# A change to a kernel

A Trainium2 kernel in Tile for eight cores. Each change is traced through the code before it is run; then its result is given, and at the end why.

## The reference

~~~python
import numpy as np
import jax
import jax.numpy as jnp
def _softmax(x, axis=-1):
    return jax.nn.softmax(x, axis=axis)
def _gelu(x):
    return jax.nn.gelu(x, approximate=True)
def _silu(x):
    return jax.nn.silu(x)
def _sigmoid(x):
    return jax.nn.sigmoid(x)
def _layernorm(x, axis=-1, eps=1e-05):
    m = jnp.mean(x, axis=axis, keepdims=True)
    v = jnp.var(x, axis=axis, keepdims=True)
    return (x - m) / jnp.sqrt(v + eps)
def _scatter_add(tgt, idx, src, axis=0):
    return tgt.at[idx].add(src)
def _segment_sum(src, seg, n):
    return jax.ops.segment_sum(src, seg, n)
kernel_name = 'mk_adaln_ffn_d1_seqx_r8_a5725b'
def setup_float32(seed: int=0):
    np.random.seed(seed)
    _w = jnp.asarray
    def _rec_inputs():
        import jax
        import jax.numpy as jnp
        _rk = jax.random.key(0)
        x = -0.000125 + 0.9999 * jax.random.normal(jax.random.fold_in(_rk, 1), (32, 128, 128), jnp.float32)
        _lenS = 128 - jax.random.randint(jax.random.fold_in(_rk, 7), (32,), 0, max(1, 128 // 4) + 1, jnp.int32)
        _lenS2 = 128 - jax.random.randint(jax.random.fold_in(_rk, 8), (32,), 0, max(1, 128 // 4) + 1, jnp.int32)
        cond_1024 = -0.00493535 + 1.00056 * jax.random.normal(jax.random.fold_in(_rk, 11), (32, 128), jnp.float32)
        return (x, cond_1024)
    x, cond_1024 = _rec_inputs()
    def _L0_cond_setup():
        import jax, jax.numpy as jnp
        import numpy as np
        import math
        N, T, D, H = (64, 64, 128, 128)
        key = jax.random.key(0)
        k1, k2, k3, k4 = jax.random.split(key, 4)
        x = jax.random.normal(k1, (N, T, D), dtype=jnp.float32)
        h0 = jax.random.normal(k2, (N, H), dtype=jnp.float32)
        Wx = jax.random.normal(k3, (D, 4 * H), dtype=jnp.float32) / math.sqrt(D)
        Wh = jax.random.normal(k4, (H, 4 * H), dtype=jnp.float32) / math.sqrt(H)
        b = jnp.zeros((4 * H,), dtype=jnp.float32)
        return {'x': x, 'h0': h0, 'Wx': Wx, 'Wh': Wh, 'b': b}
    _L0_cond_all = _L0_cond_setup()
    _L0_cond_in = {k: v for k, v in _L0_cond_all.items() if k in ('Wx', 'Wh', 'b')}
    del _L0_cond_all
    def _L0_ffn_setup():
        import jax, jax.numpy as jnp
        import numpy as np
        D, H, O, E, TOPK = (128, 512, 128, 8, 2)
        B, S = (4, 128)
        key = jax.random.key(0)
        ks = jax.random.split(key, 12)
        std = 0.02
        return {'hidden_states': jax.random.normal(ks[0], (B, S, D), dtype=jnp.float32), 'norm_weight': jnp.ones((D,), dtype=jnp.float32), 'router_w': jax.random.normal(ks[1], (E, D), dtype=jnp.float32) * std, 'sw1': jax.random.normal(ks[2], (D, H), dtype=jnp.float32) * (1.0 / np.sqrt(D)), 'sb1': jnp.zeros((H,), dtype=jnp.float32), 'sw2': jax.random.normal(ks[3], (H, O), dtype=jnp.float32) * (1.0 / np.sqrt(H)), 'sb2': jnp.zeros((O,), dtype=jnp.float32), 'ew1': jax.random.normal(ks[4], (E, D, H), dtype=jnp.float32) * (1.0 / np.sqrt(D)), 'eb1': jnp.zeros((E, H), dtype=jnp.float32), 'ew2': jax.random.normal(ks[5], (E, H, O), dtype=jnp.float32) * (1.0 / np.sqrt(H)), 'eb2': jnp.zeros((E, O), dtype=jnp.float32)}
    _L0_ffn_all = _L0_ffn_setup()
    _L0_ffn_in = {k: v for k, v in _L0_ffn_all.items() if k in ('norm_weight', 'router_w', 'sw1', 'sb1', 'sw2', 'sb2', 'ew1', 'eb1', 'ew2', 'eb2')}
    del _L0_ffn_all
    return {'x': x, 'cond_1024': cond_1024, 'L0_cond_Wx': _L0_cond_in['Wx'], 'L0_cond_Wh': _L0_cond_in['Wh'], 'L0_cond_b': _L0_cond_in['b'], 'L0_ffn_norm_weight': _L0_ffn_in['norm_weight'], 'L0_ffn_router_w': _L0_ffn_in['router_w'], 'L0_ffn_sw1': _L0_ffn_in['sw1'], 'L0_ffn_sb1': _L0_ffn_in['sb1'], 'L0_ffn_sw2': _L0_ffn_in['sw2'], 'L0_ffn_sb2': _L0_ffn_in['sb2'], 'L0_ffn_ew1': _L0_ffn_in['ew1'], 'L0_ffn_eb1': _L0_ffn_in['eb1'], 'L0_ffn_ew2': _L0_ffn_in['ew2'], 'L0_ffn_eb2': _L0_ffn_in['eb2']}
def reference_float32(x, cond_1024, L0_cond_Wx, L0_cond_Wh, L0_cond_b, L0_ffn_norm_weight, L0_ffn_router_w, L0_ffn_sw1, L0_ffn_sb1, L0_ffn_sw2, L0_ffn_sb2, L0_ffn_ew1, L0_ffn_eb1, L0_ffn_ew2, L0_ffn_eb2):
    import jax
    import jax.numpy as jnp
    def _L0_cond_ref(x, h0, Wx, Wh, b):
        import jax, jax.numpy as jnp
        import numpy as np
        import math
        N, T, D, H = (64, 64, 128, 128)
        Hdim = h0.shape[1]
        c0 = jnp.zeros_like(h0)
        xW = jnp.einsum('ntd,dk->tnk', x, Wx) + b
        def step(carry, xw_t):
            prev_h, prev_c = carry
            a = xw_t + prev_h @ Wh
            i = jax.nn.sigmoid(a[:, :Hdim])
            f = jax.nn.sigmoid(a[:, Hdim:2 * Hdim])
            o = jax.nn.sigmoid(a[:, 2 * Hdim:3 * Hdim])
            g = jnp.tanh(a[:, 3 * Hdim:])
            next_c = f * prev_c + i * g
            next_h = o * jnp.tanh(next_c)
            return ((next_h, next_c), next_h)
        _, hs = jax.lax.scan(step, (h0, c0), xW)
        return jnp.transpose(hs, (1, 0, 2))
    def _L0_ffn_ref(hidden_states, norm_weight, router_w, sw1, sb1, sw2, sb2, ew1, eb1, ew2, eb2):
        import jax, jax.numpy as jnp
        import numpy as np
        D, H, O, E, TOPK = (128, 512, 128, 8, 2)
        B, S = (4, 128)
        b, s, d = hidden_states.shape
        var = jnp.mean(jnp.square(hidden_states), axis=-1, keepdims=True)
        normed = hidden_states * jax.lax.rsqrt(var + 1e-08) * norm_weight
        shared = jnp.maximum(normed @ sw1 + sb1, 0.0) @ sw2 + sb2
        flat = normed.reshape(-1, d)
        T = flat.shape[0]
        probs = jax.nn.sigmoid(flat @ router_w.T)
        scores, idx = jax.lax.top_k(probs, TOPK)
        w = scores / (jnp.sum(scores, axis=-1, keepdims=True) + 1e-06)
        comb = jnp.zeros((T, E), dtype=flat.dtype)
        comb = comb.at[jnp.arange(T)[:, None], idx].add(w)
        h = jnp.maximum(jnp.einsum('td,edh->teh', flat, ew1) + eb1[None, :, :], 0.0)
        eo = jnp.einsum('teh,eho->teo', h, ew2) + eb2[None, :, :]
        routed = jnp.einsum('teo,te->to', eo, comb)
        return shared + routed.reshape(b, s, -1)
    x = x + _L0_ffn_ref(_L0_cond_ref(x, cond_1024, L0_cond_Wx, L0_cond_Wh, L0_cond_b), L0_ffn_norm_weight, L0_ffn_router_w, L0_ffn_sw1, L0_ffn_sb1, L0_ffn_sw2, L0_ffn_sb2, L0_ffn_ew1, L0_ffn_eb1, L0_ffn_ew2, L0_ffn_eb2)
    return x
_drawn_inputs = setup_float32
def setup_float32(seed=0):
    import zlib
    import numpy as np
    out = dict(_drawn_inputs(seed))
    spreads = {'L0_cond_b': (0.0, 0.1),
     'L0_ffn_norm_weight': (1.0, 0.2),
     'L0_ffn_sb1': (0.0, 0.1),
     'L0_ffn_sb2': (0.0, 0.1),
     'L0_ffn_eb1': (0.0, 0.1),
     'L0_ffn_eb2': (0.0, 0.1)}
    factors = {}
    for name, (base, spread) in spreads.items():
        noise = np.random.default_rng([zlib.crc32(name.encode()), seed]).standard_normal(out[name].shape)
        drawn = base * np.exp(spread * noise) if base else spread * noise
        out[name] = jnp.asarray(drawn.astype(out[name].dtype))
    for name, factor in factors.items():
        out[name] = (out[name] * factor).astype(out[name].dtype)
    return out
def setup_inputs():
    return {k: jnp.asarray(v).astype(jnp.bfloat16) for k, v in setup_float32(0).items()}
def reference(**inputs):
    out = reference_float32(**{k: v.astype(jnp.float32) for k, v in inputs.items()})
    return jax.tree.map(lambda v: v.astype(jnp.bfloat16), out)
~~~

## The kernel

This version passes the check below. Lines that stand in the diff are not repeated here, as marked.

~~~python
import numpy as np
import ml_dtypes
import concourse.bass as bass
from concourse import mybir
from concourse.kernels.custom_comms.mesh import tile_mesh_allgather_device
ACT = mybir.ActivationFunctionType
# ... lines 7 to 18 stand in the diff
def kernel(tc, ins, outs):
    nc = tc.nc
    x, out = ins["x"], outs[0]
# ... lines 22 to 54 stand in the diff
        w2 = cp.tile([128, E + 1, C, D], BF16, name="w2")
        sp.dma_start(out=w2[:, 0:E], in_=ins["L0_ffn_ew2"][:, :, :].rearrange("e (p c) o -> p e c o", c=C))
        sp.dma_start(out=w2[:, E], in_=ins["L0_ffn_sw2"][:, :].rearrange("(p c) o -> p c o", c=C))
        b1b = cp.tile([128, E + 1, C], BF16, name="b1b")
        sp.dma_start(out=b1b[:, 0:E], in_=ins["L0_ffn_eb1"][:, :].rearrange("e (p c) -> p e c", c=C))
        sp.dma_start(out=b1b[:, E], in_=ins["L0_ffn_sb1"][:].rearrange("(p c) -> p c", c=C))
        b2 = cp.tile([E + 1, D], BF16, name="b2")
        sp.dma_start(out=b2[0:E, :], in_=ins["L0_ffn_eb2"][:, :])
        sp.dma_start(out=b2[E:E + 1, :], in_=ins["L0_ffn_sb2"][:].rearrange("(a o) -> a o", a=1))
        rw = cp.tile([E, D], BF16, name="rw")
# ... lines 65 to 112 stand in the diff
                if i >= len(blocks):
                    return []
                s0, n = GROUPS[g]
                R = n * B
                k0, m = blocks[i]
                bank = pg.tile([128, 4, KB, R], F32, name=f"bank{g}")
                banks[g, i] = bank
# ... lines 120 to 140 stand in the diff
            for i, (k0, m) in enumerate(blocks):
                todo = [xpart(g, i + 1) for g in range(len(GROUPS))]
# ... lines 143 to 251 stand in the diff
                lo = W - 1 + L
                hf = hnat[g][:, :, lo:lo + L * (n - 1) + 1:L]
                nxt = [(s0, n - 1, hsave[g][:, :, 1:n], csave[g][:, :, 1:n], 0)]
                if g + 1 < len(GROUPS):
                    nxt.append((s0 + n - 1, 1, hsave[g + 1][:, :, 0:1], csave[g + 1][:, :, 0:1], n - 1))
                for d0, m, hs, cs, o0 in nxt:
                    pool.tensor_tensor(diff[:, 0, :, d0:d0 + m], hf[:, :, o0:o0 + m], hs, ALU.subtract)
                    pool.tensor_tensor(diff[:, 1, :, d0:d0 + m], cfin[g][:, :, o0:o0 + m], cs, ALU.subtract)
            dfl = diff[:].rearrange("p a b s -> p (a b s)")
            good = cp.tile([128, 2 * B * NB], BF16, name="good")
            pool.tensor_tensor(dfl, dfl, dfl, ALU.mult)
            pool.tensor_scalar(good[:], dfl, TOL * TOL, None, ALU.is_le)
            cnt = pm.tile([1, 2 * B * NB], F32, name="cnt", tag="m")
            pe.matmul(cnt[:], ones[:, 0:1], good[:], start=True, stop=True)
            tot = cp.tile([1, 1], F32, name="tot")
# ... lines 267 to 296 stand in the diff
~~~

## The check

Each version is built for the chip and then run in the instruction-level simulator with its race detector on. The run must end, and the outputs must be finite and agree with the reference within bounds. A version can fail by a data race, a semaphore race, a deadlock, NaN or inf, wrong values, a read of memory that it has not written, or a refusal by the build. The simulator fills memory that was never written with NaN and refuses most reads of bytes that still belong to an earlier tile. Tile gives a tile its slot at its first write; tiles of one tag take their slots in the order in which the code first writes them, while other ready work may be reordered; a deadlock over slots is found when the kernel is built. The race detector takes semaphore waits and drains, with what follows from them, as order. Queue order serves between TensorE's matmuls and transposes, except in the row-tile case below; on another engine it does not order a compute instruction's write after an earlier compute instruction's read, whatever the distance. It also counts as data races, when nothing orders them, two engines on one PSUM bank and 32-partition quadrant, reads included; two matmuls from different row tiles of one tiling mode into one bank and quadrant; and two Pool instructions in which different Q7 cores both read or both write the same 16 partitions, the cores being counted from each operand's start partition. A wait on an engine's compute instruction covers its earlier compute instructions. Most reads of SBUF or PSUM bytes last written under another tensor's name are refused, padding included.

## Change 1, to the kernel above

~~~diff
--- before.py
+++ after.py
@@ -7,12 +7,13 @@
 ALU = mybir.AluOpType
 F32, BF16, F16, I32 = mybir.dt.float32, mybir.dt.bfloat16, mybir.dt.float16, mybir.dt.int32
 B, T = 4, 128
-W, L, S = 24, 4, 26
-GROUPS = [(0, 9), (9, 9), (18, 8)]
+W, L, S = 24, 8, 13
+GROUPS = [(0, 5), (5, 4), (9, 4)]
 N = W + L
 TP = W + L * S
-TOL = 2.0 ** -8
+TOL = 2.0 ** -9
 E, H, D, C = 8, 512, 128, 4
+J = 4
 def input_shard_spec():
     cores = ("core_a", "core_b", "hbm")
     return {"x": (cores, None, None), "cond_1024": (cores, None)}
@@ -22,33 +23,33 @@
     pe, act, dve, pool, sp = nc.tensor, nc.scalar, nc.vector, nc.gpsimd, nc.sync
     with tc.sbuf_pool(name="const", bufs=1) as cp, \
             tc.sbuf_pool(name="work", bufs=3) as wp, \
-            tc.sbuf_pool(name="h1p", bufs=3) as hp:
+            tc.sbuf_pool(name="h1p", bufs=3) as hp, \
+            tc.psum_pool(name="pm", bufs=2) as pm:
         act.preload_act_table_set("sigmoid_and_others")
-        xN = cp.tile([128, B, D], BF16, name="xN")
-        sp.dma_start(out=xN[:], in_=x[:, :, :].rearrange("b t d -> t b d"))
+        xr = cp.tile([128, J, D], BF16, name="xr")
+        sp.dma_start(out=xr[:].rearrange("p j d -> p (j d)"),
+                     in_=x[:, :, :].flatten().rearrange("(p f) -> p f", p=128))
+        wx = cp.tile([128, 512], BF16, name="wx")
+        act.dma_start(out=wx[:], in_=ins["L0_cond_Wx"][:, :])
         ident_d = nc.inline_tensor(np.eye(128, dtype=ml_dtypes.bfloat16), name="ident")
         ident = cp.tile([128, 128], BF16, name="identity")
         sp.dma_start(out=ident[:], in_=ident_d[:, :])
-        wx = cp.tile([128, 512], BF16, name="wx")
-        act.dma_start(out=wx[:], in_=ins["L0_cond_Wx"][:, :])
         wh = cp.tile([128, 512], BF16, name="wh")
         act.dma_start(out=wh[:], in_=ins["L0_cond_Wh"][:, :])
         RM = max(n for _, n in GROUPS) * B
         KB = 512 // (4 * RM)
         selv = np.zeros((4, 4, KB * RM), np.float32)
-        selv[0, 0] = 0.5
-        selv[1, 1] = 0.5
-        selv[2, 3] = 0.5
-        selv[3, 2] = 1.0
+        for row, slot in enumerate((0, 1, 3, 2)):
+            selv[row, slot] = 1.0
         sel_d = nc.inline_tensor(selv.reshape(4, -1).astype(ml_dtypes.bfloat16), name="sel")
         sel = cp.tile([128, 4, KB, RM], BF16, name="sel_t")
         brow = cp.tile([128, 128], BF16, name="brow")
         pool.memset(sel[:], 0.0)
         pool.memset(brow[:], 0.0)
         sp.dma_start(out=sel[0:4].rearrange("p g k r -> p (g k r)"), in_=sel_d[:, :])
-        sp.dma_start(out=brow[0:4, :], in_=ins["L0_cond_b"][:].rearrange("(g d) -> g d", g=4))
+        act.dma_start(out=brow[0:4, :], in_=ins["L0_cond_b"][:].rearrange("(g d) -> g d", g=4))
         cond = cp.tile([B, D], BF16, name="cond")
-        act.dma_start(out=cond[:], in_=ins["cond_1024"][:, :])
+        sp.dma_start(out=cond[:], in_=ins["cond_1024"][:, :])
         w1 = cp.tile([128, E + 1, H], BF16, name="w1")
         sp.dma_start(out=w1[:, 0:E, :], in_=ins["L0_ffn_ew1"][:, :, :].rearrange("e d h -> d e h"))
         sp.dma_start(out=w1[:, E, :], in_=ins["L0_ffn_sw1"][:, :])
@@ -65,48 +66,19 @@
         sp.dma_start(out=rw[:], in_=ins["L0_ffn_router_w"][:, :])
         nwb = cp.tile([128, 1], BF16, name="nwb")
         sp.dma_start(out=nwb[:], in_=ins["L0_ffn_norm_weight"][:].rearrange("(p a) -> p a", a=1))
-        wxs = cp.tile([128, 512], BF16, name="wxs")
-        dve.tensor_scalar(wxs[:, 0:384], wx[:, 0:384], 0.5, None, ALU.mult)
-        dve.tensor_copy(wxs[:, 384:512], wx[:, 384:512])
-        whs = cp.tile([128, 512], BF16, name="whs")
-        dve.tensor_scalar(whs[:, 0:384], wh[:, 0:384], 0.25, None, ALU.mult)
-        dve.tensor_scalar(whs[:, 384:512], wh[:, 384:512], 0.5, None, ALU.mult)
         gcol = [slice(0, 128), slice(128, 256), slice(384, 512), slice(256, 384)]
         xT = cp.tile([128, B, TP], BF16, name="xT")
         if TP > T:
             pool.memset(xT[:, :, T:TP], 0.0)
+        hq = cp.tile([128, J, B, T // J], F16, name="hq")
         hnat, hsave, csave, cfin = [], [], [], []
-        for g, (s0, n) in enumerate(GROUPS):
-            hnat.append(cp.tile([128, B, L * (n - 1) + N], F16, name=f"hnat{g}"))
-            hsave.append(cp.tile([128, B, n], F16, name=f"hsave{g}"))
-            csave.append(cp.tile([128, B, n], F32, name=f"csave{g}"))
-        def cell(bank4, hrhs, c_in, out_h, tag, R, shape):
-            for g in range(4):
-                pe.matmul(bank4(g, g + 1), whs[:, gcol[g]], hrhs, start=False, stop=True, skip_group_check=True)
-            nst = wp.tile([128, 4, R], F32, name=f"st{tag}")
-            act.activation(c_in[:, 0:3, :], bank4(0, 3), ACT.Tanh)
-            og = wp.tile([128, R], F32, name=f"og{tag}")
-            act.activation(og[:], bank4(3, 4), ACT.Tanh)
-            pr = wp.tile([128, 2, R], F32, name=f"pr{tag}")
-            dve.scalar_tensor_tensor(pr[:], c_in[:, 0:2, :], 1.0, c_in[:, 2:4, :], ALU.add, ALU.mult)
-            dve.scalar_tensor_tensor(nst[:, 3, :], pr[:, 1, :], 0.5, pr[:, 0, :], ALU.mult, ALU.add)
-            tcell = wp.tile([128, R], F32, name=f"tc{tag}")
-            act.activation(tcell[:], nst[:, 3, :], ACT.Tanh, scale=0.5)
-            dve.scalar_tensor_tensor(out_h, shape(og[:]), 1.0, shape(tcell[:]), ALU.add, ALU.mult)
-            return nst
-        with tc.psum_pool(name="px", bufs=1) as px, tc.psum_pool(name="pg", bufs=2) as pg:
-            xps = px.tile([128, B, T], BF16, name="xps", tag="m")
-            for b in range(B):
-                pe.transpose(xps[:, b, :], xN[:, b, :], ident[:])
-            dve.tensor_copy(xT[:, :, 0:T], xps[:])
-            cps = px.tile([128, B], BF16, name="cps", tag="m")
+        with tc.psum_pool(name="pg", bufs=2) as pg:
+            for j in range(J):
+                xps = pm.tile([128, 128], BF16, name="xps", tag="m")
+                pe.transpose(xps[:], xr[:, j, :], ident[:])
+                dve.tensor_copy(xT[:, :, j:T:J], xps[:].rearrange("d (b q) -> d b q", b=B))
+            cps = pm.tile([128, B], BF16, name="cps", tag="m")
             pe.transpose(cps[:], cond[:], ident[0:B, 0:B])
-            h0 = cp.tile([128, B], F16, name="h0")
-            dve.tensor_scalar(h0[:], cps[:], 2.0, None, ALU.mult)
-            rps = px.tile([128, E], BF16, name="rps", tag="m")
-            pe.transpose(rps[:], rw[:], ident[0:E, 0:E])
-            rT = cp.tile([128, E], BF16, name="rT")
-            dve.tensor_copy(rT[:], rps[:])
             banks = {}
             blocks = [(k0, min(KB, N - k0)) for k0 in range(0, N, KB)]
             def xpart(g, i):
@@ -120,21 +92,33 @@
                 base = xT[:, 0:B, L * s0 + k0:L * s0 + k0 + m]
                 rhs = bass.AP(base.tensor, base.offset, [base.ap[0], [1, m], [TP, B], [L, n]])
                 def xm(q):
-                    pe.matmul(bank[:, q, 0:m, :], wxs[:, gcol[q]], rhs, start=(q == 0), stop=False,
+                    pe.matmul(bank[:, q, 0:m, :], wx[:, gcol[q]], rhs, start=(q == 0), stop=False,
                               skip_group_check=True)
                 def bm(q):
                     pe.matmul(bank[:, q, 0:m, :], brow[:], sel[:, q, 0:m, 0:R], start=False, stop=False,
                               skip_group_check=True)
                 return [(f, q) for q in range(4) for f in (xm, bm)]
-            sts, hprev = [], []
+            def bs(a):
+                return a.rearrange("p (b s) -> p b s", b=B)
+            gates, cells, hprev, cprev = [], [], [], []
             for g, (s0, n) in enumerate(GROUPS):
-                st = wp.tile([128, 4, n * B], F32, name=f"st{g}")
-                dve.memset(st[:, 3, :], 0.0)
-                sts.append(st)
+                R = n * B
+                hnat.append(cp.tile([128, B, L * (n - 1) + N], F16, name=f"hnat{g}"))
+                hsave.append(cp.tile([128, B, n], F16, name=f"hsave{g}"))
+                csave.append(cp.tile([128, B, n], F32, name=f"csave{g}"))
+                gates.append([cp.tile([128, 2, R, 2], F32, name=f"gate{g}_{u}") for u in range(2)])
+                cells.append([cp.tile([128, R, 2], F32, name=f"cell{g}_{u}") for u in range(2)])
+                for u in range(2):
+                    dve.memset(gates[g][u][:], 0.0)
+                c0 = wp.tile([128, R, 2], F32, name=f"c{g}")
+                dve.memset(c0[:], 0.0)
+                cprev.append(c0)
                 hz = cp.tile([128, B, n], F16, name=f"hz{g}")
                 pool.memset(hz[:], 0.0)
                 if g == 0:
-                    dve.tensor_copy(hz[:, :, 0], h0[:])
+                    dve.tensor_copy(hz[:, :, 0], cps[:])
+                    hz0 = cp.tile([128, B], F16, name="hz0")
+                    dve.tensor_copy(hz0[:], cps[:])
                 hprev.append(hz[:])
                 for f, q in xpart(g, 0):
                     f(q)
@@ -143,109 +127,135 @@
                 for kk in range(m):
                     k = k0 + kk
                     for g, (s0, n) in enumerate(GROUPS):
+                        R = n * B
                         bank = banks[g, i]
                         hv = hnat[g][:, :, k:k + L * (n - 1) + 1:L]
+                        gt, cl = gates[g][k % 2], cells[g][k % 2]
                         with tc.high_priority(offset=300):
-                            sts[g] = cell(lambda a, z: (bank[:, a, kk, :] if z == a + 1 else bank[:, a:z, kk, :]),
-                                          hprev[g], sts[g], hv, g, n * B,
-                                          lambda a: a.rearrange("p (b s) -> p b s", b=B))
-                        hprev[g] = hv
+                            for q in range(4):
+                                pe.matmul(bank[:, q, kk, :], wh[:, gcol[q]], hprev[g], start=False, stop=True,
+                                          skip_group_check=True)
+                            act.activation(gt[:, :, :, 1], bank[:, 0:2, kk, :], ACT.Sigmoid)
+                            act.activation(cl[:, :, 0], bank[:, 2, kk, :], ACT.Tanh)
+                            og = wp.tile([128, R], F32, name=f"og{g}")
+                            act.activation(og[:], bank[:, 3, kk, :], ACT.Sigmoid)
+                            dve.tensor_tensor(cl[:, :, 1], gt[:, 1, :, 1], cprev[g][:, :, 1], ALU.mult)
+                            cn = wp.tile([128, R, 2], F32, name=f"c{g}")
+                            dve.tensor_tensor_scan(cn[:].rearrange("p r u -> p (r u)"),
+                                                   gt[:, 0].rearrange("p r u -> p (r u)"),
+                                                   cl[:].rearrange("p r u -> p (r u)"), 0.0, ALU.mult, ALU.add)
+                            tcell = wp.tile([128, R], F32, name=f"tc{g}")
+                            act.activation(tcell[:], cn[:, :, 1], ACT.Tanh)
+                            dve.tensor_tensor(hv, bs(og[:]), bs(tcell[:]), ALU.mult)
+                        hprev[g], cprev[g] = hv, cn
                         td = todo[g]
                         for f, q in td[len(td) * kk // m:len(td) * (kk + 1) // m]:
                             f(q)
                         if k == W - 1:
                             pool.tensor_copy(hsave[g][:], hv)
-                            pool.tensor_copy(csave[g][:], sts[g][:, 3, :].rearrange("p (b s) -> p b s", b=B))
+                            pool.tensor_copy(csave[g][:], bs(cn[:, :, 1]))
+                        if k == W - 1 and g == 0:
+                            for j in range(J):
+                                pool.tensor_copy(hq[:, j, :, 0:W // J], hnat[0][:, :, j:W:J])
+                        if k >= W:
+                            q0 = (L * s0 + k) // J
+                            pool.tensor_copy(hq[:, k % J, :, q0:q0 + L // J * (n - 1) + 1:L // J], hv)
             for g, (s0, n) in enumerate(GROUPS):
-                cfin.append(sts[g][:, 3, :].rearrange("p (b s) -> p b s", b=B))
-        b1 = cp.tile([128, E + 1, C], F32, name="b1")
-        pool.tensor_copy(b1[:], b1b[:])
-        nws = cp.tile([128, 1], F32, name="nws")
-        pool.tensor_scalar(nws[:], nwb[:], float(np.sqrt(128.0)), None, ALU.mult)
-        ones = cp.tile([128, 128], BF16, name="ones")
-        pool.memset(ones[:], 1.0)
-        mhalf = cp.tile([128, 4], F32, name="mhalf")
-        pool.memset(mhalf[:], -0.5)
-        res = cp.tile([128, B, D], BF16, name="res")
-        def ffn(pieces, tag, pz, po, pm):
-            sq = cp.tile([128, B, T], BF16, name=f"sq{tag}")
-            for lo, hi, src in pieces:
-                dve.tensor_tensor(sq[:, :, lo:hi], src, src, ALU.mult)
-            sps = pm.tile([128, 4], F32, name="sps", tag="m")
-            for j in range(4):
-                pe.matmul(sps[:, j:j + 1], sq[:, j, :], ones[:, 0:1], start=True, stop=True)
-            ssum = cp.tile([128, 4], F32, name=f"ssum{tag}")
-            dve.tensor_scalar(ssum[:], sps[:], 128 * 4e-8, None, ALU.add)
-            rtok = cp.tile([128, 4], F32, name=f"rtok{tag}")
-            pool.tensor_tensor(rtok[:], ssum[:], mhalf[:], ALU.pow)
-            rtok16 = cp.tile([128, 4], F16, name=f"rtok16{tag}")
-            pool.tensor_copy(rtok16[:], rtok[:])
-            rs = pm.tile([128, B, T], F32, name="rs", tag="m")
-            for j in range(4):
-                pe.matmul(rs[:, j, :], rtok16[:, j:j + 1].broadcast_to([128, 128]), ident[:],
-                          start=True, stop=True)
-            hn = cp.tile([128, B, T], F16, name=f"hn{tag}")
-            for lo, hi, src in pieces:
-                dve.scalar_tensor_tensor(hn[:, :, lo:hi], src, nws[:], rs[:, :, lo:hi], ALU.mult, ALU.mult)
-            hnf = hn[:].rearrange("p b t -> p (b t)")
-            lps = pm.tile([128, 4, E], F32, name="lps", tag="m")
-            for j in range(4):
-                pe.matmul(lps[:, j, :], hn[:, j, :], rT[:], start=True, stop=True)
-            prob = cp.tile([128, 4, E], F32, name=f"prob{tag}")
-            act.activation(prob[:], lps[:], ACT.Sigmoid)
-            m8 = cp.tile([128, 4, 8], F32, name=f"m8{tag}")
-            for j in range(4):
-                dve.max(m8[:, j, :], prob[:, j, :])
-            den = cp.tile([128, 4], F32, name=f"den{tag}")
-            dve.scalar_tensor_tensor(den[:], m8[:, :, 0], 1e-6, m8[:, :, 1], ALU.add, ALU.add)
-            rden = cp.tile([128, 4], F32, name=f"rden{tag}")
-            dve.reciprocal(rden[:], den[:])
-            dve.memset(m8[:, :, 2:8], -1.0)
-            rest = cp.tile([128, 4, E], F32, name=f"rest{tag}")
-            for j in range(4):
-                dve.match_replace(rest[:, j, :], m8[:, j, :], prob[:, j, :], 0.0)
-            comb = cp.tile([128, 4, E], F32, name=f"comb{tag}")
-            dve.tensor_tensor(comb[:], prob[:], rest[:], ALU.subtract)
-            dve.tensor_tensor(comb[:], comb[:], rden[:].unsqueeze(2).broadcast_to([128, 4, E]), ALU.mult)
-            comb9 = cp.tile([128, 4, E + 1], BF16, name=f"comb9{tag}")
-            dve.memset(comb9[:, :, E:E + 1], 1.0)
-            dve.tensor_copy(comb9[:, :, 0:E], comb[:])
-            cT = pm.tile([E + 1, 512], BF16, name="cT", tag="m")
-            for j in range(4):
-                pe.transpose(cT[:, 128 * j:128 * j + 128], comb9[:, j, :], ident[:])
-            combT = cp.tile([E + 1, 512], BF16, name=f"combT{tag}")
-            dve.tensor_copy(combT[:], cT[:])
-            acc = cp.tile([128, 4, D], F32, name=f"acc{tag}")
-            for e in range(E + 1):
-                h1 = hp.tile([128, C, 512], BF16, name="h1")
-                for c in range(C):
-                    z = pz.tile([128, 512], F32, name="z")
-                    pe.matmul(z[:], w1[:, e, c::C], hnf, start=True, stop=True)
-                    if c != 3:
-                        act.activation(h1[:, c, :], z[:], ACT.Relu, bias=b1[:, e, c:c + 1])
-                    else:
-                        dve.tensor_scalar(h1[:, c, :], z[:], b1[:, e, c:c + 1], 0.0, ALU.add, ALU.max)
-                o = po.tile([128, 4, D], F32, name="o")
-                for j in range(4):
+                cfin.append(bs(cprev[g][:, :, 1]))
+            rps = pm.tile([128, E], BF16, name="rps", tag="m")
+            pe.transpose(rps[:], rw[:], ident[0:E, 0:E])
+            rT = cp.tile([128, E], BF16, name="rT")
+            dve.tensor_copy(rT[:], rps[:])
+            b1 = cp.tile([128, E + 1, C], F32, name="b1")
+            pool.tensor_copy(b1[:], b1b[:])
+            nws = cp.tile([128, 1], F32, name="nws")
+            pool.tensor_scalar(nws[:], nwb[:], float(np.sqrt(128.0)), None, ALU.mult)
+            ones = cp.tile([128, 128], BF16, name="ones")
+            pool.memset(ones[:], 1.0)
+            mhalf = cp.tile([128, 2], F32, name="mhalf")
+            pool.memset(mhalf[:], -0.5)
+            res = cp.tile([128, J, D], BF16, name="res")
+            def norm_router(pr, t=""):
+                t = t + str(pr)
+                hsrc = hq[:, 2 * pr:2 * pr + 2].rearrange("p j b q -> p (j b q)")
+                sq = cp.tile([128, 256], BF16, name="sq" + t)
+                dve.tensor_tensor(sq[:], hsrc, hsrc, ALU.mult)
+                sps = pm.tile([128, 2], F32, name="sps", tag="m")
+                for j in range(2):
+                    pe.matmul(sps[:, j:j + 1], sq[:, 128 * j:128 * j + 128], ones[:, 0:1], start=True, stop=True)
+                ssum = cp.tile([128, 2], F32, name="ssum" + t)
+                dve.tensor_scalar(ssum[:], sps[:], 128 * 1e-8, None, ALU.add)
+                rtok = cp.tile([128, 2], F16, name="rtok" + t)
+                pool.tensor_tensor(rtok[:], ssum[:], mhalf[:], ALU.pow)
+                rs = pm.tile([128, 256], F32, name="rs", tag="m")
+                for j in range(2):
+                    pe.matmul(rs[:, 128 * j:128 * j + 128], rtok[:, j:j + 1].broadcast_to([128, 128]), ident[:],
+                              start=True, stop=True)
+                hn = cp.tile([128, 256], F16, name="hn" + t)
+                dve.scalar_tensor_tensor(hn[:], hsrc, nws[:], rs[:], ALU.mult, ALU.mult)
+                lps = pm.tile([128, 2, E], F32, name="lps", tag="m")
+                for j in range(2):
+                    pe.matmul(lps[:, j, :], hn[:, 128 * j:128 * j + 128], rT[:], start=True, stop=True)
+                prob = cp.tile([128, 2, E], F32, name="prob" + t)
+                act.activation(prob[:], lps[:], ACT.Sigmoid)
+                m8 = cp.tile([128, 2, 8], F32, name="m8" + t)
+                for j in range(2):
+                    dve.max(m8[:, j, :], prob[:, j, :])
+                den = cp.tile([128, 2], F32, name="den" + t)
+                dve.scalar_tensor_tensor(den[:], m8[:, :, 0], 1e-6, m8[:, :, 1], ALU.add, ALU.add)
+                rden = cp.tile([128, 2], F32, name="rden" + t)
+                dve.reciprocal(rden[:], den[:])
+                dve.memset(m8[:, :, 2:8], -1.0)
+                rest = cp.tile([128, 2, E], F32, name="rest" + t)
+                for j in range(2):
+                    dve.match_replace(rest[:, j, :], m8[:, j, :], prob[:, j, :], 0.0)
+                comb = cp.tile([128, 2, E], F32, name="comb" + t)
+                dve.tensor_tensor(comb[:], prob[:], rest[:], ALU.subtract)
+                dve.tensor_tensor(comb[:], comb[:], rden[:].unsqueeze(2).broadcast_to([128, 2, E]), ALU.mult)
+                comb9 = cp.tile([128, 2, E + 1], BF16, name="comb9" + t)
+                dve.memset(comb9[:, :, E:E + 1], 1.0)
+                dve.tensor_copy(comb9[:, :, 0:E], comb[:])
+                cT = pm.tile([E + 1, 256], BF16, name="cT", tag="m")
+                for j in range(2):
+                    pe.transpose(cT[:, 128 * j:128 * j + 128], comb9[:, j, :], ident[:])
+                combT = cp.tile([E + 1, 256], BF16, name="combT" + t)
+                dve.tensor_copy(combT[:], cT[:])
+                return hn, comb, combT
+            nr = [norm_router(0), norm_router(1)]
+        def ffn(pr, hn, comb, combT, pz, po, t=""):
+            acc = cp.tile([128, 2, D], F32, name=f"acc{t}{pr}")
+            order = [0, 1, 2, E, 3, 4, 5, 6, 7]
+            for ei, e in enumerate(order):
+                h1 = hp.tile([128, C, 256], BF16, name="h1")
+                for cc in range(2):
+                    z = pz.tile([128, 2, 256], F32, name="z")
+                    for u in range(2):
+                        c = 2 * cc + u
+                        pe.matmul(z[:, u, :], w1[:, e, c::C], hn[:], start=True, stop=True)
+                    for u in range(2):
+                        c = 2 * cc + u
+                        if c < 2 or (c == 2 and ei % 3 != 2):
+                            act.activation(h1[:, c, :], z[:, u, :], ACT.Relu, bias=b1[:, e, c:c + 1])
+                        else:
+                            dve.tensor_scalar(h1[:, c, :], z[:, u, :], b1[:, e, c:c + 1], 0.0, ALU.add, ALU.max)
+                o = po.tile([128, 2, D], F32, name="o")
+                for j in range(2):
                     cols = slice(128 * j, 128 * j + 128)
+                    for c in range(C):
+                        pe.matmul(o[:, j, :], h1[:, c, cols], w2[:, e, c, :], start=(c == 0),
+                                  stop=(c == C - 1 and e != E))
                     if e == E:
-                        pe.matmul(o[:, j, :], combT[:, cols], b2[:], start=True, stop=False)
-                    for c in range(C):
-                        pe.matmul(o[:, j, :], h1[:, c, cols], w2[:, e, c, :], start=(c == 0 and e != E),
-                                  stop=(c == C - 1))
+                        pe.matmul(o[:, j, :], combT[:, cols], b2[:], start=False, stop=True)
                 if e == E:
-                    dve.tensor_tensor(res[:], o[:], acc[:], ALU.add)
+                    dve.tensor_tensor(acc[:], o[:], acc[:], ALU.add)
                 else:
-                    for j in range(4):
-                        dve.scalar_tensor_tensor(acc[:, j, :], o[:, j, :], comb[:, j, e:e + 1],
-                                                 xN[:, j, :] if e == 0 else acc[:, j, :], ALU.mult, ALU.add)
-        pieces = []
-        for g, (s0, n) in enumerate(GROUPS):
-            lo = 0 if g == 0 else L * s0 + W
-            hi = min(T, L * (s0 + n) + W)
-            pieces.append((lo, hi, hnat[g][:, :, lo - L * s0:hi - L * s0]))
-        with tc.psum_pool(name="pz", bufs=4) as pz, tc.psum_pool(name="po", bufs=2) as po, \
-                tc.psum_pool(name="pm", bufs=2) as pm:
+                    for j in range(2):
+                        dst = res[:, 2 * pr + j, :] if e == order[-1] else acc[:, j, :]
+                        dve.scalar_tensor_tensor(dst, o[:, j, :], comb[:, j, e:e + 1],
+                                                 xr[:, 2 * pr + j, :] if e == 0 else acc[:, j, :], ALU.mult, ALU.add)
+        with tc.psum_pool(name="pz", bufs=4) as pz, tc.psum_pool(name="po", bufs=2) as po:
+            for pr in range(2):
+                ffn(pr, *nr[pr], pz, po)
             NB = S - 1
             diff = cp.tile([128, 2, B, NB], F32, name="diff")
             for g, (s0, n) in enumerate(GROUPS):
@@ -267,30 +277,36 @@
             dve.reduce_sum(tot[:], cnt[:], axis=mybir.AxisListType.X)
             flag = cp.tile([1, 1], I32, name="flag")
             dve.tensor_scalar(flag[:], tot[:], float(128 * 2 * B * NB) - 0.5, None, ALU.is_lt)
-            ffn(pieces, "", pz, po, pm)
             _, (bad,) = nc.values_load_multi_w_load_instructions(flag[0:1, 0:1], min_val=0, max_val=1)
             with tc.If(bad > 0):
-                hseq = cp.tile([128, T, B], F16, name="hseq")
                 hst = cp.tile([128, B], F16, name="hst")
-                cst = cp.tile([128, 4, B], F32, name="cst")
-                dve.tensor_copy(hst[:], h0[:])
-                dve.memset(cst[:, 3, :], 0.0)
-                with tc.For_i(0, T, 1) as t:
-                    bk = pm.tile([128, 4, B], F32, name="bk", tag="m")
-                    pe.matmul(bk[:], brow[:], sel[:, :, 0, 0:B], start=True, stop=False, skip_group_check=True)
-                    for q in range(4):
-                        pe.matmul(bk[:, q, :], wxs[:, gcol[q]], xT[:, :, bass.ds(t, 1)], start=False, stop=False,
-                                  skip_group_check=True)
-                    nst = cell(lambda a, z: (bk[:, a, :] if z == a + 1 else bk[:, a:z, :]),
-                               hst[:], cst, hst[:], "f", B, lambda a: a)
-                    dve.tensor_copy(cst[:, 3, :], nst[:, 3, :])
-                    pool.tensor_copy(hseq[:, bass.ds(t, 1), :].rearrange("p a b -> p (a b)"), hst[:])
-                ffn([(0, T, hseq[:].rearrange("p t b -> p b t"))], "f", pz, po, pm)
-        every = cp.tile([128, 8, B, D], BF16, name="every")
-        tile_mesh_allgather_device(tc, every[:].rearrange("p r j d -> p r (j d)"),
-                                   res[:].rearrange("p j d -> p (j d)"), "R p f -> S p R f",
+                cst = cp.tile([128, B], F32, name="cst")
+                dve.tensor_copy(hst[:], hz0[:])
+                dve.memset(cst[:], 0.0)
+                with tc.For_i(0, T // J, 1) as q:
+                    for j in range(J):
+                        bk = pm.tile([128, 4, B], F32, name="bk", tag="m")
+                        pe.matmul(bk[:], brow[:], sel[:, :, 0, 0:B], start=True, stop=False, skip_group_check=True)
+                        for a in range(4):
+                            pe.matmul(bk[:, a, :], wx[:, gcol[a]], xT[:, :, bass.ds(q * J + j, 1)], start=False,
+                                      stop=False, skip_group_check=True)
+                            pe.matmul(bk[:, a, :], wh[:, gcol[a]], hst[:], start=False, stop=True,
+                                      skip_group_check=True)
+                        sg = wp.tile([128, 4, B], F32, name="sgf")
+                        act.activation(sg[:], bk[:], ACT.Sigmoid)
+                        gg = wp.tile([128, B], F32, name="ggf")
+                        act.activation(gg[:], bk[:, 2, :], ACT.Tanh)
+                        dve.tensor_tensor(gg[:], gg[:], sg[:, 0, :], ALU.mult)
+                        dve.tensor_tensor(cst[:], cst[:], sg[:, 1, :], ALU.mult)
+                        dve.tensor_tensor(cst[:], cst[:], gg[:], ALU.add)
+                        act.activation(gg[:], cst[:], ACT.Tanh)
+                        dve.tensor_tensor(hst[:], gg[:], sg[:, 3, :], ALU.mult)
+                        pool.tensor_copy(hq[:, j, :, bass.ds(q, 1)].rearrange("p b a -> p (b a)"), hst[:])
+                for pr in range(2):
+                    ffn(pr, *norm_router(pr, "f"), pz, po, "f")
+        every = cp.tile([128, 8, J * D], BF16, name="every")
+        tile_mesh_allgather_device(tc, every[:], res[:].rearrange("p j d -> p (j d)"), "R p f -> S p R f",
                                    replica_groups=[list(range(8))])
-        o4 = out[:, :, :].rearrange("g t d -> t g d")
-        ev = every[:].rearrange("p r j d -> p (r j) d")
-        for q, eng in enumerate((sp, act)):
-            eng.dma_start(out=o4[:, 16 * q:16 * q + 16], in_=ev[:, 16 * q:16 * q + 16])
+        of = out[:, :, :].flatten().rearrange("(r p f) -> p r f", r=8, p=128)
+        for u, eng in enumerate((sp, act)):
+            eng.dma_start(out=of[:, 4 * u:4 * u + 4], in_=every[:, 4 * u:4 * u + 4])
~~~

### Trace

Step 1. The hunks in order.
- Constants: `W, L, S = 24, 8, 13`, GROUPS (0,5),(5,4),(9,4), TOL halved, `J = 4`.
- Setup: `pm` (2 PSUM slots, tag "m") becomes the outer pool; `xr` replaces `xN`; `selv` uses ones; some DMAs change queue.
- Weights: `wxs`/`whs` go; `hq` appears; `px` goes; `xT` is filled by four transposes.
- Per-group state: `gates`, `cells`, `c0`, `hz`, `hz0`.
- The cell: sigmoid gates and a `tensor_tensor_scan`; `hq` is filled by Pool.
- FFN: split into `norm_router` and `ffn(pr)`, two halves of 256 tokens.
- Tail: fallback loop of 32 trips by 4, gather and output layout.

Step 2. PSUM space. RM = 20, KB = 512 // 80 = 6, so `bank0` takes 4*6*20*4 = 1920 bytes and fits one bank; R = 16 gives 1536. Three names at `bufs=2` make 6 banks, plus 2 for `pm`: 8. Later `z` is [128,2,256] F32 = 2048 bytes, four of them, `o` two, `pm` two: again 8. The total is full, not over.

Step 3. Token layout. `(p f)` with p=128 puts rows 4p..4p+3 on partition p, so p = 32b+q and t = 4q+j. The transpose of `xr[:, j, :]` has columns (b q), and `xT[:, :, j:T:J]` takes q=0..31. TP = 24+104 = 128 = T, so the skipped memset leaves no column unwritten. The last read is 8*9+31+8*3 = 127, the last column.

Step 4. Bias and gate slots. `enumerate((0, 1, 3, 2))` sends rows i,f,o,g to slots 0,1,3,2; `gcol` orders slots i,f,g,o. They match. The `sel` row is 4*6*20 = 480, equal to the DMA row. The 0.5 and 0.25 factors vanish together with the tanh form, and h is now unscaled; `hz` takes `cps` without the factor 2.

Step 5. Accumulation in a bank. Blocks start at 0,6,...,30; the last has m=2. `xm(0)` alone has start=True and clears the bank's bits; the other slots' first matmuls overwrite, `bm` adds, and the `wh` matmul adds. The Trainium skill's PSUM page allows exactly this one clear per bank and quadrant with disjoint columns. ACT reads `bank[:, 0:2, kk, :]` while PE may want the next kk; Tile serializes engine pairs on one bank within a tensor.

Step 6. Does the scan compute the cell? `gates` is zeroed and only index u=1 is written. At u=0: 0*state + tanh(g) = g. At u=1: i*g + `cl[:, :, 1]`, which is f*c_prev. So `cn[:, :, 1]` is the new c. Could uninitialized `cells` enter as NaN? `cl[:, :, 0]` is written by ACT and `cl[:, :, 1]` by DVE on every step before the scan, so both halves are covered. `c0` is zeroed whole. The flattened views are contiguous, F32, start at partition 0. Two buffers by `k % 2` are persistent tiles, so their reuse is a tracked dependency.

Step 7. Recurrent reads. Chunk s at step k writes local position 8s+k; chunk s-1 writes the same position eight steps later. The next step's `hprev` reads immediately after its own write, before that overwrite. Size for n=5 is 32+32 = 64; last index 31+32 = 63.

Step 8. `hq` coverage. At k=23, group 0 copies `hnat[0][:, :, j:W:J]`, 6 columns for each j, positions 0..23, all last written by chunk 0. At k=24, s0=0: j=0, q0=6, step 2, n=5: q = 6,8,..,14, meaning t = 24,32,..,56. At k=31, s0=9: j=3, q0 = 103//4 = 25, q = 25..31, t = 103..127. Chunks 0..12 times 8 steps cover 24..127 once. No column stays unwritten.

Step 9. Convergence test. `hsave` of chunk s is at 8s+23; `hf` with lo=31 gives chunk s-1 at 8(s-1)+31, the same time. Diff indices: 0..3, 4; 5..7, 8; 9..11, total NB = 12. `cfin` keeps the last `c{g}` tile, whose slot no later tile takes. Halving TOL matches unscaled h.

Step 10. Router. `hsrc` flattens (j b q) to 256 contiguous; tokens in each j are 32b+q, the partition order of `xr`. `128 * 1e-8` with `sqrt(128)` gives the reference norm. `rtok` is written F16 by Pool's power; the largest possible value is (1.28e-6)^-0.5, about 884, in range. In `pm`, sps, rs, lps, cT pass through two slots; each tile's release depends only on earlier tiles and its own reader, so no slot cycle forms.

Step 11. FFN. Two start=True matmuls share `z`, on disjoint columns, each a one-matmul group, so the second clears only bits. ACT and DVE may read `z[:, 0]` and `z[:, 1]` from one bank: a collision for unordered readers. Tile orders any two engines on a bank of one tensor, reads included. In `o`, j=0 finishes, b2 term too, before j=1's start, in PE queue order. With order [0,1,2,E,3..7], `acc` begins at e=0 with `xr`, E adds, and e=7 writes `res`; both halves fill four j.

Step 12. Fallback. `hst` from `hz0`, `cst` zeroed; gates sg[0],sg[1],sg[3] and tanh of slot 2 agree with step 4. `q * J + j` ends at 127. One build question: `hq[:, j, :, bass.ds(q, 1)].rearrange("p b a -> p (b a)")` merges a stride-32 dim with a size-1 dim. With a of one element this is a plain [4] dim at stride 32, expressible; whether the builder accepts the merge is not shown, and no printed line refuses it. The second `res` write inside the If is tracked.

Step 13. Output. `of` is (r p f) with f=512; `res` row p holds rows 4p..4p+3, as `xr`. `every` is [128,8,512]; the two stores take ranks 0..3 and 4..7.

Step 14. No fault was found. The riskiest new access is the paired ACT/DVE read of one `z` bank, closed by Tile's bank-level ordering; next is the interleaved scan, closed by the zeroed `gates` and the two `cl` writes. The remaining doubt is the builder on the size-1 merge and `flatten`. The forecast is a pass.

Verdict before the run: it passes the check (chance of passing: 80 in 100).

### Result

The version passed the check.

## Why change 1 passed

A near version gave wrong values:

~~~text
AssertionError: relative error 8.737066e-02 > 2e-2
assert 0.08737065534920635 < 0.02
~~~

From that version to this one:

~~~diff
--- before.py
+++ after.py
@@ -225,5 +225,5 @@
         def ffn(pr, hn, comb, combT, pz, po, t=""):
             acc = cp.tile([128, 2, D], F32, name=f"acc{t}{pr}")
-            order = [E] + list(range(E))
+            order = [0, 1, 2, E, 3, 4, 5, 6, 7]
             for ei, e in enumerate(order):
                 h1 = hp.tile([128, C, 256], BF16, name="h1")
@@ -244,14 +244,14 @@
                     for c in range(C):
                         pe.matmul(o[:, j, :], h1[:, c, cols], w2[:, e, c, :], start=(c == 0),
-                                  stop=(c == C - 1 and e != order[-1]))
-                    if e == order[-1]:
+                                  stop=(c == C - 1 and e != E))
+                    if e == E:
                         pe.matmul(o[:, j, :], combT[:, cols], b2[:], start=False, stop=True)
                 if e == E:
-                    dve.tensor_tensor(acc[:], o[:], xr[:, 2 * pr:2 * pr + 2, :], ALU.add)
+                    dve.tensor_tensor(acc[:], o[:], acc[:], ALU.add)
                 else:
                     for j in range(2):
                         dst = res[:, 2 * pr + j, :] if e == order[-1] else acc[:, j, :]
-                        dve.scalar_tensor_tensor(dst, o[:, j, :], comb[:, j, e:e + 1], acc[:, j, :],
-                                                 ALU.mult, ALU.add)
+                        dve.scalar_tensor_tensor(dst, o[:, j, :], comb[:, j, e:e + 1],
+                                                 xr[:, 2 * pr + j, :] if e == 0 else acc[:, j, :], ALU.mult, ALU.add)
         with tc.psum_pool(name="pz", bufs=4) as pz, tc.psum_pool(name="po", bufs=2) as po:
             for pr in range(2):
~~~

The near version broke at the output bias. `combT` has E + 1 rows, the last from the ones written by `dve.memset(comb9[:, :, E:E + 1], 1.0)`. So `pe.matmul(o[:, j, :], combT[:, cols], b2[:], start=False, stop=True)` already yields the expert biases weighted by the routing, plus the shared bias. It must be added once, with factor 1.

Here `if e == E:` guards that matmul, and the same test selects `dve.tensor_tensor(acc[:], o[:], acc[:], ALU.add)`, the only evacuation of `o` without `comb`. The earlier passing kernel held the same pairing: bias and plain add both under `e == E`.

The near version used `order = [E] + list(range(E))` and put the bias under `if e == order[-1]:`, which is e = 7. Its `o` then went through `scalar_tensor_tensor` with `comb[:, j, e:e + 1]`, so the whole bias was multiplied by expert 7's weight, zero for tokens not routed there. That gives finite wrong values, as in `relative error 8.737066e-02 > 2e-2`. The message names no line; the cause is read from the differing lines.

Moving E to fourth place is safe because `acc` starts from `xr` at e = 0 and `res` is written at e = 7. The rule comes from the code: everything accumulated in `o` takes that evacuation's factor.

On a chip. No chip run of this version is shown, and a pass in the simulator leaves that open.

The trace in hindsight. The forecast was right. Step 11 decided it, but only in part: it followed the order, the `acc` start at e=0 and "E adds", and placed the b2 term inside `o`. It did not ask which factor that term receives, which is what the near version got wrong, and step 14 ranked the `z` bank read as the riskiest access instead.

The result settles step 12's builder doubt about the size-1 merge and step 14's about `flatten`: the build accepts both. Whether the run entered the fallback under `tc.If(bad > 0)` is not shown.

To carry over. When a loop over experts is reordered and a bias is accumulated into the same PSUM tile, check that the iteration receiving the bias evacuates it with the factor the bias needs, here 1 and not an expert's weight.
